# A change to a kernel

A Trainium2 kernel in Tile. Each change is traced through the code before it is run; then its result is given, and at the end why.

## The inputs

From the reference program:

~~~python
kernel_name = 'mk_conv_preact_d4_conv_nchw128_4a3cc7'
~~~

The reference program's inputs, by name, type and shape:

~~~text
x: float32 [8, 128, 64, 64]
L0_conv_conv_w: float32 [64, 64, 3, 3]
L0_conv_conv_b: float32 [64]
L0_conv_expand_w: float32 [64, 128]
L0_conv_concat_w: float32 [128, 64]
L0_conv_concat_b: float32 [64]
L0_conv_ln_g: float32 [64]
L0_conv_ln_b: float32 [64]
L0_conv_in_w: float32 [64, 256]
L0_conv_in_b: float32 [256]
L0_conv_conv1d_w: float32 [3, 128]
L0_conv_conv1d_b: float32 [128]
L0_conv_xproj_w: float32 [128, 36]
L0_conv_dt_w: float32 [4, 128]
L0_conv_dt_b: float32 [128]
L0_conv_A_log: float32 [128, 16]
L0_conv_D_ssm: float32 [128]
L0_conv_out_w: float32 [128, 64]
L0_conv_out_b: float32 [64]
L1_conv_w_down: float32 [128, 128, 9]
L1_conv_w_up: float32 [128, 128, 9]
L1_conv_w_right: float32 [128, 128, 9]
L1_conv_w_left: float32 [128, 128, 9]
L2_conv_w1: float32 [128, 128, 5, 1]
L2_conv_w3: float32 [128, 1, 3, 1]
L2_conv_w4: float32 [128, 3, 1, 8]
L3_conv_offset_w: float32 [27, 128, 3, 3]
L3_conv_offset_b: float32 [27]
L3_conv_dcn_w: float32 [128, 128, 3, 3]
L3_conv_dcn_b: float32 [128]
L3_conv_gamma: float32 [128]
L3_conv_beta: float32 [128]
~~~

## The kernel

This version passes the check below. Parts that the changes do not touch are left out, as marked.

~~~python
from contextlib import ExitStack
import numpy as np
import concourse.bass as bass
import concourse.tile as tile
from concourse import mybir
from concourse._compat import with_exitstack
from concourse.masks import make_identity
F32 = mybir.dt.float32
I32 = mybir.dt.int32
AF = mybir.ActivationFunctionType
ALU = mybir.AluOpType
PSUM = bass.MemoryType.PSUM
DRAM = bass.MemoryType.DRAM
P = 128
B, C, H, W = 8, 128, 64, 64
HW = H * W
NB2 = B // 2
GC, D, DI, N, R, KC = 64, 64, 128, 16, 4, 3
T = 512
TR = T // W
NCH = HW // T
KK = 9
SIDE = H + 3
DEEP = H + 4
NT = HW // P
@with_exitstack
def conv_preact_kernel(ctx: ExitStack, tc: tile.TileContext, a: dict, out: bass.AP):
    nc = tc.nc
    x_in = a["x"].rearrange("b c h w -> b c (h w)")
    y_out = out.rearrange("b c h w -> b c (h w)")
    const = ctx.enter_context(tc.tile_pool(name="const", bufs=1))
    dram = ctx.enter_context(tc.tile_pool(name="dram", bufs=1, space=DRAM))
    ident = const.tile([P, P], F32, name="ident")
    make_identity(nc, ident)
# ... lines 35 to 37 left out
    nc.gpsimd.affine_select(
        out=gview, in_=gview, pattern=[[-4, 32], [0, 4]], compare_op=ALU.is_ge,
        fill=0.0, base=0, channel_multiplier=1,
    )
    nc.gpsimd.affine_select(
        out=gview, in_=gview, pattern=[[4, 32], [0, 4]], compare_op=ALU.is_ge,
        fill=0.0, base=3, channel_multiplier=-1,
# ... lines 45 to 47 left out
    x1d = [dram.tile([C, HW], F32, name=f"x1d{b}") for b in range(B)]
    x2d = [dram.tile([C, HW], F32, name=f"x2d{b}") for b in range(B)]
    od = [dram.tile([C, HW], F32, name=f"od{b}") for b in range(B)]
    x3d = [dram.tile([C, HW], F32, name=f"x3d{b}") for b in range(B)]
    tables = [dram.tile([SIDE * DEEP, 2 * C], F32, name=f"table{b}") for b in range(B)]
    norm1 = const.tile([P, B, 2], F32, name="norm1")
    layer0(tc, a, ident, gmat, x_in, x1d, norm1)
    norm2 = {}
    with tc.tile_pool(name="x", bufs=1) as xp, tc.tile_pool(name="l1", bufs=2) as w2, tc.tile_pool(
        name="l1ps", bufs=4, space=PSUM
    ) as pp, tc.manual_schedule():
        X = [xp.tile([P, HW, NB2], F32, name=f"X{i}") for i in range(2)]
        for i in range(2):
            run(load_x(tc, w2, x1d, norm1, X[i], i))
        run(propagate(tc, a, w2, pp, X))
        for b in range(B):
            st = w2.tile([P, NCH, 6], F32, name="st2")
            run(residual(tc, w2, x1d, x2d, X[b // NB2], b, st))
            norm2[b] = group_norm(tc, w2, pp, gmat, eps, st, "ps_gn")
            keep = const.tile([P, 2], F32, name=f"norm2_{b}")
            for i in range(2):
                nc.vector.tensor_copy(keep[:, i : i + 1], norm2[b][i])
            norm2[b] = keep[:, 0:1], keep[:, 1:2]
    st = const.tile([P, B * NCH, 6], F32, name="bn_st")
    with tc.tile_pool(name="l2w", bufs=1) as wp, tc.tile_pool(name="l2", bufs=2) as w2, tc.tile_pool(
        name="l3", bufs=2) as w3, tc.tile_pool(name="l2ps", bufs=2, space=PSUM) as p2, tc.tile_pool(
        name="l3ps", bufs=3, space=PSUM
    ) as p3, tc.manual_schedule():
        two = Layer2(tc, a, ident, gmat, eps, x2d, x3d, tables, norm2, wp, w2, p2)
        three = Layer3(tc, a, ident, tables, od, st, wp, w3, p3)
        plans = {}
        for b in range(B):
            for when, what in two.plan(b).items():
                plans.setdefault(b * two.TICKS + when, []).extend(what)
        for n in range(min(plans), (B + 1) * two.TICKS):
            b, i = n // two.TICKS - 1, n % two.TICKS
            if b >= 0:
                three.tick(b, i, two.done[b])
            for f in plans.pop(n, ()):
                f()
        while three.late:
            three.tick()
    finish(tc, a, eps, od, x3d, y_out, st, const)
def layer0(tc, a, ident, gmat, x_in, x1d, norm1):
    nc = tc.nc
    CH = 2 * T
    CR = CH // W
    NCK = HW // CH
# ... lines 96 to 105 stand in the diff
                nc.sync.dma_start(t[sl], src)
            return t
        ALL, LO, HI = slice(0, P), slice(0, 64), slice(64, P)
        both = lambda src: ((LO, src), (HI, src))
        expand_t = load("expand_t", [P, D], (ALL, a["expand_t"]))
        concat_w = load("concat_w", [P, D], (ALL, a["concat_w"]))
        in_w = load("in_w", [P, 2 * DI], *both(a["in_w"]))
        xproj_w = load("xproj_w", [DI, R + 2 * N], (ALL, a["xproj_w"]))
        xdt_t = load("xdt_t", [R, DI], (slice(0, R), a["xdt_t"]))
        dt_w = load("dt_w", [R, DI], (slice(0, R), a["dt_w"]))
        concat_b = load("concat_b", [P, 1], *both(a["concat_b"]))
        ln_g = load("ln_g", [P, 1], *both(a["ln_g"]))
        ln_b = load("ln_b", [P, 1], *both(a["ln_b"]))
        in_b = load("in_b", [DI, 2], (ALL, a["in_b"]))
        c1_w = load("c1_w", [DI, KC], (ALL, a["conv1d_w"]))
        c1_rows = load("c1_rows", [P, KC * DI], (ALL, a["conv1d_rows"].to_broadcast([P, KC * DI])))
# ... lines 122 to 132 stand in the diff
            eps = wp.tile([P, 1], F32, name="eps0")
            nc.gpsimd.memset(eps, 1e-5)
            def ps_g(name):
                return pg.tile([P, T], F32, tag="g", name=name)
            avg = wp.tile([P, P], F32, name="avg")
            nc.gpsimd.memset(avg, 0.0)
            nc.gpsimd.memset(avg[LO, 0:D], 1.0 / D)
            nc.gpsimd.memset(avg[HI, D:P], 1.0 / D)
            ps = ps_g("ps_ec")
            nc.tensor.matmul(ps[LO, 0:D], lhsT=expand_t, rhs=concat_w, start=True, stop=True)
            ec = wp.tile([D, D], F32, name="ec")
            nc.vector.tensor_copy(ec, ps[LO, 0:D])
            row = wp.tile([D, 1], F32, name="row")
            nc.vector.reduce_sum(row, ec, axis=mybir.AxisListType.X)
            nc.vector.tensor_scalar_mul(row, row, -1.0 / D)
            ecc = wp.tile([D, D], F32, name="ecc")
            nc.vector.tensor_scalar_add(ecc, ec, row)
            ps = ps_g("ps_cb")
            nc.tensor.matmul(ps[:, 0:1], lhsT=avg, rhs=concat_b, start=True, stop=True)
            cbc = wp.tile([P, 1], F32, name="cbc")
            nc.vector.tensor_sub(cbc, concat_b, ps[:, 0:1])
            ps = ps_g("ps_ib")
            for i in range(2):
                nc.tensor.matmul(
                    ps[:, i : i + 1], lhsT=in_w[LO, i * DI : (i + 1) * DI], rhs=ln_b[LO], start=True, stop=True
                )
            nc.vector.tensor_add(in_b, in_b, ps[:, 0:2])
            nc.vector.tensor_scalar_mul(in_w, in_w, ln_g)
            w_k = wp.tile([P, KC, DI], F32, name="w_k")
            nc.vector.tensor_mul(
                w_k, c1_rows.rearrange("p (k i) -> p k i", i=DI), in_w[:, 0:DI].unsqueeze(1).to_broadcast([P, KC, DI])
            )
            b_xc = wp.tile([DI, KC], F32, name="b_xc")
            nc.vector.tensor_copy(b_xc[:, 0:1], c1_w[:, 2:3])
            for i in (1, 2):
                nc.vector.tensor_add(b_xc[:, i : i + 1], b_xc[:, i - 1 : i], c1_w[:, 2 - i : 3 - i])
            nc.vector.tensor_scalar(b_xc, b_xc, in_b[:, 0:1], c1_b, ALU.mult, ALU.add)
            ps = ps_g("ps_dt")
# ... lines 171 to 204 stand in the diff
                nc.tensor.matmul(ps[:, 0:1], lhsT=gmat, rhs=mv[:, 0:1], start=True, stop=True)
                nc.vector.tensor_copy(gm, ps[:, 0:1])
                dm = w2.tile([P, 3], F32, name=f"{name}_dm")
                nc.vector.tensor_sub(dm[:, 0:1], mv[:, 0:1], gm)
                nc.vector.scalar_tensor_tensor(
                    dm[:, 1:2], dm[:, 0:1], dm[:, 0:1], mv[:, 1:2], ALU.mult, ALU.add
                )
                ps = ps_g("ps_gv")
                nc.tensor.matmul(ps[:, 0:1], lhsT=gmat, rhs=dm[:, 1:2], start=True, stop=True)
                nc.vector.tensor_copy(dm[:, 2:3], ps[:, 0:1])
                return dm[:, 2:3]
            total = B * NCK
            norm0 = {}
            S = {}
            events = {}
            variances = []
            def logs(halves):
                for e, ln in halves:
                    nc.scalar.activation(ln, e, AF.Ln, bias=1.0)
                for v, _ in variances:
                    nc.scalar.activation(v, v, AF.Ln, bias=eps)
                nc.scalar.preload_act_table_set("exp_and_others")
                for v, rs in variances:
                    nc.scalar.activation(rs, v, AF.Exp, scale=-0.5)
                variances.clear()
            def at(when, what):
# ... lines 231 to 236 stand in the diff
                    at_next = lambda: nc.vector.bn_stats(st[:, i, :], xs)
                    return at_next
# ... lines 239 to 253 stand in the diff
                t0 = 16 * c
# ... lines 255 to 281 stand in the diff
                    nc.scalar.copy(s["sq"], ps)
                    variances.append((s["sq"], s["sq"]))
                def t_norm():
                    q = s["q"] = w2.tile([P, KC - 1 + T], F32, name="q")
                    if g == 0:
                        nc.gpsimd.memset(q[LO, 0 : KC - 1], 0.0)
                    nc.gpsimd.tensor_mul(q[:, KC - 1 :], s["tc"], s["sq"])
                def t_edge():
                    q = s["q"]
# ... lines 291 to 320 stand in the diff
                        s["rv"] = w2.tile([DI, 2, T], F32, name="rv", bufs=1)
                    ps = ps_g("ps_v")
                    nc.tensor.matmul(ps, lhsT=w_dt, rhs=s["xc"][:, h], start=True, stop=True)
                    nc.scalar.activation(s["e"][:, h], ps, AF.Abs, bias=dt_b)
                    nc.scalar.activation(s["rv"][:, h], ps, AF.Relu, bias=dt_b)
                def v_exp():
                    nc.scalar.activation(s["e"], s["e"], AF.Exp, scale=-1.0)
                def v_log():
                    s["ln"] = w2.tile([DI, 2, T], F32, name="ln", bufs=1)
# ... lines 330 to 359 stand in the diff
                        s["ps_c"] = ps_g("ps_c")
                        s["res"] = w2.tile([P, 2, T], F32, name="res")
                    for k in ks:
                        dy, dx = k // 3 - 1, k % 3 - 1
                        for h, sl in enumerate((HI, LO)):
                            q0 = r0 + 8 * h
                            o0, o1 = max(0, -(q0 + dy)), min(TR, H - q0 - dy)
                            c0, c1 = max(0, -dx), min(W, W - dx)
                            nc.tensor.matmul(
                                s["ps_c"].rearrange("p (r w) -> p r w", w=W)[sl, o0:o1, c0:c1],
                                lhsT=conv[HI, k, :],
                                rhs=s["xn"][HI, 1 + 8 * h + o0 + dy : 1 + 8 * h + o1 + dy, c0 + dx : c1 + dx],
                                start=(k == 4), stop=(k == taps[-1]),
                            )
                    if taps[-1] in ks:
                        for h, sl in enumerate((HI, LO)):
                            nc.scalar.activation(
# ... lines 377 to 389 stand in the diff
                    res = res.rearrange("p h t -> p (h t)")
                    nc.gpsimd.tensor_add(res, res, xr)
                    nc.sync.dma_start(x1d[b][:, g * CH : (g + 1) * CH], res)
                def out_stats():
                    if g == 0:
                        s["st"] = w2.tile([P, 8, 6], F32, name="st1")
                    else:
                        s["st"] = S[c - 1]["st"]
                    for h in range(2):
                        nc.vector.bn_stats(s["st"][:, 2 * g + h, :], s["res"][:, h])
                def out_norm():
                    mv = w2.tile([P, 2], F32, name="mv1")
                    nc.vector.bn_aggr(mv, s["st"].rearrange("p a s -> p (a s)"))
# ... lines 403 to 506 stand in the diff
                    step_decay(i + 2)
                if 0 <= i < n_steps:
                    step_scan(i)
                if 0 <= i - 1 < n_steps:
# ... lines 511 to 518 stand in the diff
        pass
def load_x(tc, pool, x1d, norm1, X, group):
    nc = tc.nc
    E = 2 * T
    for i in range(NB2):
        b = group * NB2 + i
        gm, rs = norm1[:, b, 0:1], norm1[:, b, 1:2]
        shift = pool.tile([P, 1], F32, name="shift")
        nc.vector.scalar_tensor_tensor(shift, gm, -1.0, rs, ALU.mult, ALU.mult)
        for s in range(0, HW, E):
            x = pool.tile([P, E], F32, name="x1_in", bufs=4)
            nc.sync.dma_start(x, x1d[b][:, s : s + E])
            nc.scalar.activation(X[:, s : s + E, i], x, AF.Identity, bias=shift, scale=rs)
        yield
def propagate(tc, a, wp, psum, X):
    nc = tc.nc
    K, PAD = 9, 4
    for name in ("w_down", "w_up", "w_right", "w_left"):
        w = wp.tile([P, K, P], F32, tag="w_dir", name=name, bufs=2)
        nc.sync.dma_start(w, a[name])
        if name in ("w_down", "w_up"):
            views = [v.rearrange("p (h w) b -> p h w b", w=W) for v in X]
        else:
            views = [v.rearrange("p (h w) b -> p w h b", w=W) for v in X]
        reverse = name in ("w_up", "w_left")
        for s in range(1, H):
            cur = H - 1 - s if reverse else s
            prev = cur + 1 if reverse else cur - 1
            for v in views:
                ps = psum.tile([P, W, NB2], F32, name="ps_l1")
                for k in [PAD] + [k for k in range(K) if k != PAD]:
                    c0, c1 = max(0, PAD - k), min(W, W + PAD - k)
                    nc.tensor.matmul(
                        ps[:, c0:c1, :],
                        lhsT=w[:, k, :],
                        rhs=v[:, prev, c0 + k - PAD : c1 + k - PAD, :],
                        start=(k == PAD),
                        stop=(k == K - 1),
                    )
                nc.vector.scalar_tensor_tensor(v[:, cur], ps, 0.0, v[:, cur], ALU.max, ALU.add)
                yield
def group_norm(tc, pool, psum, gmat, eps, st, tag):
    nc = tc.nc
    mv = pool.tile([P, 2], F32, name="gn_mv")
    nc.vector.bn_aggr(mv, st.rearrange("p a s -> p (a s)"))
    ps = psum.tile([P, T], F32, tag=tag, name="gn_ps")
    nc.tensor.matmul(ps[:, 0:1], lhsT=gmat, rhs=mv[:, 0:1], start=True, stop=True)
    n = pool.tile([P, 4], F32, name="gn", bufs=4)
    gm, rs, shift, dm = (n[:, i : i + 1] for i in range(4))
    nc.vector.tensor_copy(gm, ps[:, 0:1])
    nc.vector.tensor_sub(dm, mv[:, 0:1], gm)
    nc.vector.scalar_tensor_tensor(rs, dm, dm, mv[:, 1:2], ALU.mult, ALU.add)
    nc.tensor.matmul(ps[:, 1:2], lhsT=gmat, rhs=rs, start=True, stop=True)
    nc.scalar.activation(rs, ps[:, 1:2], AF.Sqrt, bias=eps)
    nc.vector.reciprocal(rs, rs)
    nc.vector.scalar_tensor_tensor(shift, gm, -1.0, rs, ALU.mult, ALU.mult)
    return rs, shift
def residual(tc, pool, x1d, x2d, X, b, st):
    nc = tc.nc
    for g in range(NCH):
        s = slice(g * T, (g + 1) * T)
# ... lines 580 to 584 left out
        nc.vector.bn_stats(st[:, g, :], x2)
        yield
class Layer2:
    TICKS = 96
    def __init__(self, tc, a, ident, gmat, eps, x2d, x3d, tables, norm2, wp, w2, pp):
        self.tc, self.ident, self.gmat, self.eps = tc, ident, gmat, eps
        self.x2d, self.x3d, self.tables, self.norm2 = x2d, x3d, tables, norm2
        self.w2, self.pp = w2, pp
# ... lines 593 to 600 left out
        for k in range(3):
            nc.vector.tensor_copy(
                self.w4[:, k, :].rearrange("p (i g) -> p i g", g=8),
                w4s[:, k, :].unsqueeze(1).to_broadcast([P, 16, 8]),
# ... lines 605 to 613 left out
        for half in range(2):
            sl = slice(half * 64, half * 64 + 64)
            nc.gpsimd.iota(
                base_i[sl, :, :, :, 0], pattern=[[2, NT], [1, 3], [0, 3]],
                base=half - 1, channel_multiplier=0,
            )
            nc.gpsimd.iota(
                base_i[sl, :, :, :, 1], pattern=[[0, NT], [0, 3], [1, 3]],
                base=-1, channel_multiplier=1,
            )
        self.base = wp.tile([P, NT, 2 * KK], F32, name="base")
        nc.vector.tensor_copy(self.base, base_i.rearrange("p t i j c -> p t (i j c)"))
        zero = wp.tile([DEEP, 4, C], F32, name="zero")
        nc.vector.memset(zero, 0.0)
        for b in range(B):
            tab = tables[b].rearrange("(x y) (s c) -> x y s c", y=DEEP, c=C)
# ... lines 630 to 633 left out
        self.x3h = wp.tile([P, H // 2 + 2, W], F32, name="x3h")
        nc.vector.memset(self.x3h, 0.0)
        edge = wp.tile([P, 1], F32, name="edge")
        nc.vector.tensor_add(edge, ident[:, W - 1 : W], ident[:, P - 1 : P])
        self.inside = wp.tile([P, 1], F32, name="inside")
        nc.vector.tensor_scalar(self.inside, edge, -1.0, 1.0, ALU.mult, ALU.add)
        self.done = {}
    def plan(self, b):
        nc, w2, pp = self.nc, self.w2, self.pp
        events = {}
        def at(when, f, *args):
            events.setdefault(when, []).append(lambda: f(*args))
        rows = lambda ap: ap.rearrange("p (r w) -> p r w", w=W)
        x2_rows, x3_rows = rows(self.x2d[b]), rows(self.x3d[b])
        S = {}
        def x2_load(g):
            lo, hi = max(0, g * TR - 1), min(H, g * TR + TR + 3)
            S["x2", g] = w2.tile([P, TR + 4, W], F32, name="x2", bufs=3)
            at_ = lo - (g * TR - 1)
            nc.sync.dma_start(S["x2", g][:, at_ : at_ + hi - lo, :], x2_rows[:, lo:hi, :])
            S["in", g] = lo, hi, at_
        def x2_norm(g):
            rs, shift = self.norm2[b]
            lo, hi, at_ = S["in", g]
            S["xn", g] = w2.tile([P, TR + 4, W], F32, name="xn2")
            sl = slice(at_, at_ + hi - lo)
            nc.scalar.activation(S["xn", g][:, sl, :], S["x2", g][:, sl, :], AF.Identity, bias=shift, scale=rs)
        def t1_product(g):
            r0 = g * TR
            first, last = (r0 + 1 if g else 0), min(H, r0 + TR + 1)
            t1 = S["t1", g] = w2.tile([P, TR + 2, W], F32, name="t1")
            if g == 0:
                nc.vector.memset(t1[:, 0, :], 0.0)
            else:
                nc.scalar.copy(t1[:, 0:2, :], S["t1", g - 1][:, TR : TR + 2, :])
            if last < r0 + TR + 1:
                nc.vector.memset(t1[:, TR + 1, :], 0.0)
            for a0, a1 in ([(0, 1)] if g == 0 else []) + [(r0 + 1, last)]:
                ps = pp.tile([P, TR, W], F32, tag="l2a", name="ps_t1")
                for k in (2, 0, 1, 3, 4):
# ... lines 674 to 676 left out
                    i0 = k - 2 - (r0 - 1)
                    nc.tensor.matmul(
                        ps[:, o0 - a0 : o1 - a0, :],
                        lhsT=self.w1[:, k, :],
                        rhs=S["xn", g][:, i0 + o0 : i0 + o1, :],
# ... lines 682 to 684 left out
                nc.scalar.copy(t1[:, a0 - r0 + 1 : a1 - r0 + 1, :], ps[:, 0 : a1 - a0, :])
        def t4_product(g):
            ps = S["t4", g] = pp.tile([P, TR, W], F32, tag="l2b", name="ps_t4", bufs=1)
            for k in (1, 0, 2):
                dx = 2 * (k - 1)
                c0, c1 = max(0, -dx), min(W, W - dx)
                nc.tensor.matmul(
                    ps[:, :, c0:c1],
                    lhsT=self.w4[:, k, :],
                    rhs=S["xn", g][:, 1 : 1 + TR, c0 + dx : c1 + dx],
# ... lines 695 to 697 left out
        def t3_start(g):
            acc = S["acc", g] = pp.tile([P, TR, W], F32, tag="l2a", name="ps_t3")
            nc.scalar.activation(acc, S["t1", g][:, 0:TR, :], AF.Identity, scale=self.w3[:, 0:1])
        def t3_gate(g):
            acc, t1, t4 = S["acc", g], S["t1", g], S["t4", g]
            nc.vector.scalar_tensor_tensor(acc, t1[:, 1 : 1 + TR, :], self.w3[:, 1:2], acc, ALU.mult, ALU.add)
            t3 = w2.tile([P, TR, W], F32, name="t3")
            nc.vector.scalar_tensor_tensor(t3, t1[:, 2 : 2 + TR, :], self.w3[:, 2:3], acc, ALU.mult, ALU.add)
# ... lines 706 to 709 left out
        def x3_stats(g):
            if g == 0:
                S["st"] = w2.tile([P, NCH, 6], F32, name="st3")
            nc.vector.bn_stats(S["st"][:, g, :], S["x3", g])
        def x3_norm_stats():
            S["n3"] = group_norm(self.tc, w2, pp, self.gmat, self.eps, S["st"], "l2a")
        HR = H // 2
        def x3_load(u):
            r0 = u * HR
            lo, hi = max(0, r0 - 1), min(H, r0 + HR + 1)
            S["x3h"] = self.x3h
            S["at"] = slice(lo - (r0 - 1), hi - (r0 - 1))
            nc.sync.dma_start(S["x3h"][:, S["at"], :], x3_rows[:, lo:hi, :])
        def x3_norm():
            rs, shift = S["n3"]
            v = S["x3h"][:, S["at"], :]
            nc.scalar.activation(v, v, AF.Identity, bias=shift, scale=rs)
        def tokens(u, g, slot):
            tab = self.tables[b].rearrange("(x y) (s c) -> x y s c", y=DEEP, c=C)
            x3 = S["x3h"].rearrange("p r w -> p (r w)")
            ps = pp.tile([P, 4, P], F32, tag="l2a", name="ps_tok")
            for j in range(4):
                at_ = (1 + 2 * (4 * g + j)) * W + slot
                nc.tensor.transpose(ps[:, j, :], x3[:, at_ : at_ + P], self.ident)
            if slot == 0:
                S["tok"] = w2.tile([P, 4, 2, C], F32, name="tok")
                nc.scalar.copy(S["tok"][:, :, 0, :], ps)
                return
            tok = S["tok"]
            nc.scalar.activation(tok[:, :, 1, :], ps, AF.Identity, scale=self.inside)
            for r in range(2):
                y0 = 2 + u * HR + 8 * g + r
                lo = r * W
                nc.sync.dma_start(
                    tab[2 : 2 + W, y0 : y0 + 7 : 2, :, :].rearrange("x y s c -> x y (s c)"),
                    tok[lo : lo + W].rearrange("p y s c -> p y (s c)"),
                )
                nc.sync.dma_start(tab[1:2, y0 : y0 + 7 : 2, 1, :], tok[lo : lo + 1, :, 0, :])
        def offsets(ks, u):
            if 4 in ks:
                S["off"] = pp.tile([P, TR, W], F32, tag="l2b", name="ps_off", bufs=1)
            for k in ks:
                dy, dx = k // 3 - 1, k % 3 - 1
                c0, c1 = max(0, -dx), min(W, W - dx)
                for j in range(4):
                    r0 = u * HR + j * TR
# ... lines 756 to 782 left out
        def positions():
# ... lines 784 to 786 left out
            S["mask"] = w2.tile([P, NT, KK], F32, name="mask", bufs=1)
# ... lines 788 to 805 left out
        def weights(dy):
            lo, hi = S["up"], S["pos"]
# ... lines 808 to 840 left out
class Layer3:
# ... lines 842 to 844 left out
        self.ident, self.tables, self.od, self.st = ident, tables, od, st
        self.w2, self.pp = w2, pp
# ... lines 847 to 882 left out
        ps = self.pp.tile([P, self.G3, P], F32, name="ps_s")
# ... lines 884 to 894 left out
        ps = self.pp.tile([P, N2], F32, name="ps_o", bufs=1)
# ... lines 896 to 900 left out
    def bias(self, b, t0, ps):
# ... lines 902 to 905 left out
        self.nc.scalar.activation(o, ps, AF.Identity, bias=self.dcn_b)
# ... lines 907 to 917 left out
def finish(tc, a, eps, od, x3d, y_out, st, wp):
# ... lines 919 to 924 left out
    mv = wp.tile([P, 2], F32, name="bn_mv")
# ... lines 926 to 930 left out
    with tc.tile_pool(name="l3e", bufs=4) as ep:
# ... lines 932 to 994 left out
~~~

## The check

Each version is built for the chip and then run in the instruction-level simulator with its race detector on. The run must end, and the outputs must be finite and agree with the reference within bounds. A version can fail by a data race, a semaphore race, a deadlock, NaN or inf, wrong values, a read of memory that it has not written, or a refusal by the build. The simulator fills memory that was never written with NaN and refuses most reads of bytes that still belong to an earlier tile. Tile gives a tile its slot at its first write; tiles of one tag take their slots in the order in which the code first writes them, while other ready work may be reordered; a deadlock over slots is found when the kernel is built. The race detector takes semaphore waits and drains, with what follows from them, as order. Queue order serves between TensorE's matmuls and transposes, except in the row-tile case below; on another engine it does not order a compute instruction's write after an earlier compute instruction's read, whatever the distance. It also counts as data races, when nothing orders them, two engines on one PSUM bank and 32-partition quadrant, reads included; two matmuls from different row tiles of one tiling mode into one bank and quadrant; and two Pool instructions in which different Q7 cores both read or both write the same 16 partitions, the cores being counted from each operand's start partition. A wait on an engine's compute instruction covers its earlier compute instructions. Most reads of SBUF or PSUM bytes last written under another tensor's name are refused, padding included.

## Change 1, to the kernel above

~~~diff
--- before.py
+++ after.py
@@ -96,10 +96,9 @@
     with ExitStack() as ctx:
         wp = ctx.enter_context(tc.tile_pool(name="l0w", bufs=1))
         w2 = ctx.enter_context(tc.tile_pool(name="l0", bufs=2))
-        pu = ctx.enter_context(tc.tile_pool(name="l0u", bufs=2, space=PSUM))
-        pdt = ctx.enter_context(tc.tile_pool(name="l0dt", bufs=1, space=PSUM))
+        pu = ctx.enter_context(tc.tile_pool(name="l0u", bufs=1, space=PSUM))
         py = ctx.enter_context(tc.tile_pool(name="l0y", bufs=1, space=PSUM))
-        pg = ctx.enter_context(tc.tile_pool(name="l0g", bufs=1, space=PSUM))
+        pg = ctx.enter_context(tc.tile_pool(name="l0g", bufs=2, space=PSUM))
         def load(name, shape, *parts):
             t = wp.tile(shape, F32, name=name)
             for sl, src in parts:
@@ -122,11 +121,16 @@
         c1_b = load("c1_b", [DI, 1], (ALL, a["conv1d_b"]))
         dt_b = load("dt_b", [DI, 1], (ALL, a["dt_b"]))
         d_ssm = load("d_ssm", [DI, 1], (ALL, a["D_ssm"]))
-        a_neg = load("a_neg", [DI, N], (ALL, a["A_log"]))
         conv = load("conv", [P, 9, GC], (HI, a["conv_w"]))
         out_w = load("out_w", [DI, D], (ALL, a["out_w"]))
         out_b = load("out_b", [P, 1], *both(a["out_b"]))
         conv_b = load("conv_b", [P, 1], *both(a["conv_b"]))
+        where_d = lambda q: 32 * (q % 4) + 16 * (q // 4)
+        a_neg = wp.tile([P, 8, 2], F32, name="a_neg")
+        for q in range(8):
+            d0 = where_d(q)
+            for k in range(2):
+                nc.sync.dma_start(a_neg[:, q, k : k + 1], a["A_log"][d0 : d0 + 16, 8 * k : 8 * k + 8].unsqueeze(2))
         with tc.manual_schedule():
             nc.scalar.preload_act_table_set("exp_and_others")
             nc.vector.tensor_add(out_b, out_b, concat_b)
@@ -171,34 +175,24 @@
             nc.tensor.matmul(ps[:, 0:DI], lhsT=xdt_t, rhs=dt_w, start=True, stop=True)
             w_dt = wp.tile([DI, DI], F32, name="w_dt")
             nc.vector.tensor_copy(w_dt, ps[:, 0:DI])
-            w_bc = wp.tile([DI, 2, 8, N], F32, name="w_bc")
+            w_bc = wp.tile([DI, 2, 2, 16, 8], F32, name="w_bc")
             for i in range(2):
-                nc.vector.tensor_copy(
-                    w_bc[:, i], xproj_w[:, R + i * N : R + (i + 1) * N].unsqueeze(1).to_broadcast([DI, 8, N])
-                )
+                for k in range(2):
+                    r0 = R + i * N + 8 * k
+                    nc.vector.tensor_copy(
+                        w_bc[:, i, k], xproj_w[:, r0 : r0 + 8].unsqueeze(1).to_broadcast([DI, 16, 8])
+                    )
             nc.scalar.activation(a_neg, a_neg, AF.Exp)
             nc.vector.tensor_scalar_mul(a_neg, a_neg, -1.0)
-            quad = wp.tile([P, 32], F32, name="quad")
-            nc.vector.tensor_copy(quad, ident[:, 0:32])
-            for j in range(1, 4):
-                nc.vector.tensor_add(quad, quad, ident[:, 32 * j : 32 * j + 32])
-            m_u = wp.tile([P, 4, 8, N], F32, name="m_u")
-            nc.vector.tensor_copy(
-                m_u, quad.rearrange("p (r d) -> p r d", d=8).unsqueeze(3).to_broadcast([P, 4, 8, N])
-            )
-            m_dt = wp.tile([P, 4, 8, N], F32, name="m_dt")
-            nc.vector.tensor_mul(
-                m_dt, m_u, a_neg.unsqueeze(1).unsqueeze(1).to_broadcast([P, 4, 8, N])
-            )
-            m_y = wp.tile([P, 4, 32], F32, name="m_y")
+            m_y = wp.tile([P, 2, 32], F32, name="m_y")
             nc.gpsimd.memset(m_y, 1.0)
             nc.gpsimd.affine_select(
-                out=m_y, in_=m_y, pattern=[[128, 4], [-16, 32]], compare_op=ALU.is_ge,
+                out=m_y, in_=m_y, pattern=[[128, 2], [-8, 32]], compare_op=ALU.is_ge,
                 fill=0.0, base=0, channel_multiplier=1,
             )
             nc.gpsimd.affine_select(
-                out=m_y, in_=m_y, pattern=[[-128, 4], [16, 32]], compare_op=ALU.is_ge,
-                fill=0.0, base=15, channel_multiplier=-1,
+                out=m_y, in_=m_y, pattern=[[-128, 2], [8, 32]], compare_op=ALU.is_ge,
+                fill=0.0, base=7, channel_multiplier=-1,
             )
             def norm_product(mv, gm, name):
                 ps = ps_g("ps_gn")
@@ -231,6 +225,7 @@
                 events.setdefault(when, []).append(what)
             def plan_stats(b, t0):
                 st = w2.tile([P, 8, 6], F32, name="st0")
+                n0 = norm0[b] = {}
                 def part(i):
                     xs = w2.tile([P, T], F32, name="x_st")
                     nc.sync.dma_start(xs, x_in[b][:, i * T : (i + 1) * T])
@@ -239,15 +234,28 @@
                 def done():
                     mv = w2.tile([P, 2], F32, name="mv0")
                     nc.vector.bn_aggr(mv, st.rearrange("p a s -> p (a s)"))
-                    gm = w2.tile([P, 1], F32, name="gm0")
-                    rs = w2.tile([P, 1], F32, name="rs0")
-                    variances.append((norm_product(mv, gm, "n0"), rs))
-                    norm0[b] = gm, rs
+                    n0["gm"] = w2.tile([P, 1], F32, name="gm0")
+                    n0["rs"] = w2.tile([P, 1], F32, name="rs0")
+                    variances.append((norm_product(mv, n0["gm"], "n0"), n0["rs"]))
+                def fold():
+                    gm, rs = n0["gm"], n0["rs"]
+                    n0["shift"] = w2.tile([P, 1], F32, name="shift0")
+                    nc.vector.scalar_tensor_tensor(n0["shift"], gm, -1.0, rs, ALU.mult, ALU.mult)
+                    for name, w, bias in (("ecc", ecc, cbc), ("ec", ec, out_b)):
+                        own = n0[name] = w2.tile([D, 2, D], F32, name=f"{name}_b")
+                        nc.vector.tensor_scalar_mul(own, w.unsqueeze(1).to_broadcast([D, 2, D]), rs[LO])
+                        ps = ps_g("ps_fold")
+                        nc.tensor.matmul(
+                            ps[:, 0:1], lhsT=own.rearrange("p i d -> p (i d)"), rhs=gm[LO], start=True, stop=True
+                        )
+                        n0[name, "b"] = w2.tile([P, 1], F32, name=f"{name}_bias")
+                        nc.vector.tensor_sub(n0[name, "b"], bias, ps[:, 0:1])
                 for i in range(8):
                     box = {}
                     at(t0 + 2 * i, lambda i=i, box=box: box.update(f=part(i)))
                     at(t0 + 2 * i + 3, lambda box=box: box["f"]())
                 at(t0 + 20, done)
+                at(t0 + 37, fold)
             def plan_chunk(c):
                 b, g = c // NCK, c % NCK
                 r0 = g * CR
@@ -255,27 +263,19 @@
                 s = S[c] = {}
                 lo, hi = max(0, r0 - 1), min(H, r0 + CR + 1)
                 first = lo - (r0 - 1)
-                n_rows = hi - lo
+                rows = slice(first, first + hi - lo)
                 def load_x():
-                    s["xr"] = w2.tile([P, CR + 2, W], F32, name="xr", bufs=4)
-                    nc.sync.dma_start(
-                        s["xr"][:, first : first + n_rows, :], x_in[b].rearrange("p (r w) -> p r w", w=W)[:, lo:hi, :]
-                    )
-                def normalize():
-                    gm, rs = norm0[b]
-                    s["xn"] = w2.tile([P, CR + 2, W], F32, name="xn", bufs=4)
-                    sl = slice(first, first + n_rows)
-                    nc.vector.tensor_scalar(s["xn"][:, sl, :], s["xr"][:, sl, :], gm, rs, ALU.subtract, ALU.mult)
-                def half_x(h, rows=LO):
-                    return s["xn"][rows, 1 + 8 * h : 9 + 8 * h, :].rearrange("p r w -> p (r w)")
+                    s["xf"] = w2.tile([D, 2, T], F32, name="xf")
+                    nc.sync.dma_start(s["xf"], x_in[b][LO, g * CH : (g + 1) * CH].rearrange("p (h t) -> p h t", h=2))
                 def t_product():
+                    n0 = norm0[b]
                     ps = ps_g("ps_t")
                     for h, sl in enumerate((LO, HI)):
-                        nc.tensor.matmul(ps[sl, :], lhsT=ecc, rhs=half_x(h), start=True, stop=True)
-                    s["tc"] = w2.tile([P, T], F32, name="tcen")
-                    s["sq"] = w2.tile([P, T], F32, name="sq")
-                    nc.scalar.activation(s["sq"], ps, AF.Square, bias=cbc)
-                    nc.scalar.activation(s["tc"], ps, AF.Identity, bias=cbc)
+                        nc.tensor.matmul(ps[sl, :], lhsT=n0["ecc"][:, 0, :], rhs=s["xf"][:, h], start=True, stop=True)
+                    s["tc"] = w2.tile([P, T], F32, name="tcen", bufs=1)
+                    s["sq"] = w2.tile([P, T], F32, name="sq", bufs=1)
+                    nc.scalar.activation(s["sq"], ps, AF.Square, bias=n0["ecc", "b"])
+                    nc.scalar.activation(s["tc"], ps, AF.Identity, bias=n0["ecc", "b"])
                 def t_var():
                     ps = ps_g("ps_var")
                     nc.tensor.matmul(ps, lhsT=avg, rhs=s["sq"], start=True, stop=True)
@@ -291,30 +291,31 @@
                     if g:
                         nc.scalar.copy(q[LO, 0 : KC - 1], S[c - 1]["q"][HI, T:])
                     nc.scalar.copy(q[HI, 0 : KC - 1], q[LO, T:])
-                def xs_product(h):
-                    q, sl = s["q"], (LO, HI)[h]
-                    if h == 0:
-                        s["xz"] = w2.tile([DI, 4, T], F32, name="xz", bufs=1)
-                    ps = ps_g("ps_x")
+                def xs_product():
+                    q = s["q"]
+                    s["act"] = w2.tile([DI, 4, T], F32, name="act")
+                    s["xc"], s["zs"] = s["act"][:, 0:2], s["act"][:, 2:4]
+                    ps = [ps_g("ps_x") for _ in range(2)]
                     for k in range(KC):
-                        nc.tensor.matmul(
-                            ps, lhsT=w_k[sl, k, :], rhs=q[sl, k : k + T], start=(k == 0), stop=(k == KC - 1)
-                        )
-                    edge = KC - 1 if g == 0 and h == 0 else 0
-                    x = s["xz"][:, h]
-                    nc.scalar.activation(x[:, edge:], ps[:, edge:], AF.Identity, bias=b_xc[:, 2:3])
-                    for i in range(edge):
-                        nc.scalar.activation(x[:, i : i + 1], ps[:, i : i + 1], AF.Identity, bias=b_xc[:, i : i + 1])
-                def z_product(h):
-                    q, sl = s["q"], (LO, HI)[h]
-                    ps = ps_g("ps_z")
-                    nc.tensor.matmul(ps, lhsT=in_w[sl, DI:], rhs=q[sl, KC - 1 :], start=True, stop=True)
-                    nc.scalar.activation(s["xz"][:, 2 + h], ps, AF.Identity, bias=in_b[:, 1:2])
-                def silu():
-                    act = w2.tile([DI, 4, T], F32, name="act", bufs=3)
-                    nc.scalar.activation(act, s["xz"], AF.Silu)
+                        for h, sl in enumerate((LO, HI)):
+                            nc.tensor.matmul(
+                                ps[h], lhsT=w_k[sl, k, :], rhs=q[sl, k : k + T], start=(k == 0), stop=(k == KC - 1)
+                            )
+                    for h in range(2):
+                        edge = KC - 1 if g == 0 and h == 0 else 0
+                        x = s["xc"][:, h]
+                        nc.scalar.activation(x[:, edge:], ps[h][:, edge:], AF.Silu, bias=b_xc[:, 2:3])
+                        for i in range(edge):
+                            nc.scalar.activation(x[:, i : i + 1], ps[h][:, i : i + 1], AF.Silu, bias=b_xc[:, i : i + 1])
                     nc.scalar.preload_act_table_set("exp_and_others")
-                    s["xc"], s["zs"] = act[:, 0:2], act[:, 2:4]
+                def z_product():
+                    q = s["q"]
+                    ps = [ps_g("ps_z") for _ in range(2)]
+                    for h, sl in enumerate((LO, HI)):
+                        nc.tensor.matmul(ps[h], lhsT=in_w[sl, DI:], rhs=q[sl, KC - 1 :], start=True, stop=True)
+                    for h in range(2):
+                        nc.scalar.activation(s["zs"][:, h], ps[h], AF.Silu, bias=in_b[:, 1:2])
+                    nc.scalar.preload_act_table_set("exp_and_others")
                 def v_product(h):
                     if h == 0:
                         s["e"] = w2.tile([DI, 2, T], F32, name="e", bufs=1)
@@ -330,30 +331,46 @@
                     logs([(s["e"], s["ln"])])
                 def v_round():
                     s["w"] = w2.tile([DI, 2, T], F32, name="w", bufs=1)
-                    nc.vector.tensor_scalar(s["w"], s["e"], 1.0, 1.0, ALU.add, ALU.subtract)
+                    nc.gpsimd.tensor_scalar(s["w"], s["e"], 1.0, 1.0, ALU.add, ALU.subtract)
+                    nc.gpsimd.tensor_sub(s["w"], s["e"], s["w"])
                 def v_sum(h):
                     if h == 0:
                         s["dt"] = w2.tile([DI, 2, T], F32, name="dt")
                         s["u"] = w2.tile([DI, 2, T], F32, name="u")
                     w, dt = s["w"][:, h], s["dt"][:, h]
-                    nc.gpsimd.tensor_sub(w, s["e"][:, h], w)
                     nc.gpsimd.tensor_add(w, w, s["ln"][:, h])
                     nc.gpsimd.tensor_add(dt, w, s["rv"][:, h])
                     nc.gpsimd.tensor_mul(s["u"][:, h], dt, s["xc"][:, h])
-                def bc_product(i, h):
-                    if i == 0:
-                        s["bc", h] = w2.tile([P, 2, T], F32, name="bc", bufs=3)
-                    ps = ps_g("ps_bc")
+                def b_product(h):
+                    s["B", h] = pu.tile([P, 2, T], F32, name="B_ps")
+                    for k in range(2):
+                        nc.tensor.matmul(
+                            s["B", h][:, k], lhsT=w_bc[:, 0, k].rearrange("p d n -> p (d n)"), rhs=s["xc"][:, h],
+                            start=True, stop=True,
+                        )
+                def c_product(h, k):
+                    if k == 0:
+                        s["C", h] = w2.tile([P, 2, T], F32, name="C", bufs=3)
+                    ps = ps_g("ps_C")
                     nc.tensor.matmul(
-                        ps, lhsT=w_bc[:, i].rearrange("p d n -> p (d n)"), rhs=s["xc"][:, h], start=True, stop=True
+                        ps, lhsT=w_bc[:, 1, k].rearrange("p d n -> p (d n)"), rhs=s["xc"][:, h], start=True, stop=True
                     )
-                    nc.scalar.copy(s["bc", h][:, i], ps)
+                    nc.scalar.copy(s["C", h][:, k], ps)
                 def y_gate(h):
                     y = s["y", h] = w2.tile([DI, T], F32, name="y", bufs=3)
                     nc.vector.scalar_tensor_tensor(y, s["xc"][:, h], d_ssm, s["ps_y", h], ALU.mult, ALU.add)
                 def y_mul(h):
                     y = s["y", h]
                     nc.gpsimd.tensor_mul(y, y, s["zs"][:, h])
+                def load_again():
+                    s["xr"] = w2.tile([P, CR + 2, W], F32, name="xr")
+                    nc.sync.dma_start(s["xr"][:, rows, :], x_in[b].rearrange("p (r w) -> p r w", w=W)[:, lo:hi, :])
+                def normalize():
+                    n0 = norm0[b]
+                    s["xn"] = w2.tile([P, CR + 2, W], F32, name="xn", bufs=1)
+                    nc.scalar.activation(
+                        s["xn"][HI, rows, :], s["xr"][HI, rows, :], AF.Identity, bias=n0["shift"][HI], scale=n0["rs"][HI]
+                    )
                 taps = [4] + [k for k in range(9) if k != 4]
                 def conv_taps(ks):
                     if 4 in ks:
@@ -377,13 +394,15 @@
                                 s["res"][HI, h], s["ps_c"][sl], AF.Relu, bias=conv_b[sl]
                             )
                 def y_product():
+                    n0 = norm0[b]
                     ps = ps_g("ps_o")
+                    x = s["xr"][LO, 1 : 1 + CR, :].rearrange("p (h r) w -> p h (r w)", h=2)
                     for h, sl in enumerate((LO, HI)):
-                        nc.tensor.matmul(ps[sl], lhsT=ec, rhs=half_x(h), start=True, stop=False)
+                        nc.tensor.matmul(ps[sl], lhsT=n0["ec"][:, 0, :], rhs=x[:, h], start=True, stop=False)
                     for h, sl in enumerate((LO, HI)):
                         nc.tensor.matmul(ps[sl], lhsT=out_w, rhs=s["y", h], start=False, stop=True)
                     for h, sl in enumerate((LO, HI)):
-                        nc.scalar.activation(s["res"][LO, h], ps[sl], AF.Relu, bias=out_b[sl])
+                        nc.scalar.activation(s["res"][LO, h], ps[sl], AF.Relu, bias=n0["ec", "b"][sl])
                 def out_add():
                     res = s["res"]
                     xr = s["xr"][:, 1 : 1 + CR, :].rearrange("p r w -> p (r w)")
@@ -403,104 +422,96 @@
                     variances.append((norm_product(mv, norm1[:, b, 0:1], "n1"), norm1[:, b, 1:2]))
                 def also(f, *args):
                     return lambda: f(*args)
-                at(t0 - 33, load_x)
-                at(t0 - 27, normalize)
-                at(t0 - 25, t_product)
-                at(t0 - 24, t_var)
+                at(t0 - 40, load_x)
+                at(t0 - 31, t_product)
+                at(t0 - 30, t_var)
                 if c == 0:
-                    at(t0 - 39, also(logs, []))
-                    at(t0 - 23, also(logs, []))
-                at(t0 - 21, t_norm)
-                at(t0 - 19, t_edge)
+                    at(t0 - 45, also(logs, []))
+                    at(t0 - 29, also(logs, []))
+                at(t0 - 27, t_norm)
+                at(t0 - 25, t_edge)
+                at(t0 - 22, xs_product)
+                at(t0 - 20, z_product)
                 for h in range(2):
-                    at(t0 - 16 + h, also(xs_product, h))
-                    at(t0 - 14 + h, also(z_product, h))
-                    at(t0 - 11 + h, also(v_product, h))
-                    at(t0 - 6 + 2 * h, also(v_sum, h))
-                    for i in range(2):
-                        at(t0 - 6 + 2 * h + i, also(bc_product, i, h))
-                    at(t0 + 10 + 8 * h, also(y_gate, h))
-                    at(t0 + 11 + 8 * h, also(y_mul, h))
-                at(t0 - 13, silu)
-                at(t0 - 10, v_exp)
-                at(t0 - 9, v_round)
-                at(t0 - 7, v_log)
-                at(t0 + 14, also(conv_taps, taps[0:5]))
-                at(t0 + 15, also(conv_taps, taps[5:9]))
-                at(t0 + 25, y_product)
-                at(t0 + 26, out_add)
-                at(t0 + 30, out_stats)
+                    at(t0 - 18 + h, also(v_product, h))
+                    at(t0 - 12 + 2 * h, also(v_sum, h))
+                    for k in range(2):
+                        at(t0 - 4 + 8 * h + k, also(c_product, h, k))
+                    at(t0 - 1 + 8 * h, also(b_product, h))
+                    at(t0 + 11 + 8 * h, also(y_gate, h))
+                    at(t0 + 12 + 8 * h, also(y_mul, h))
+                at(t0 - 16, v_exp)
+                at(t0 - 15, v_round)
+                at(t0 - 13, v_log)
+                at(t0 + 6, load_again)
+                at(t0 + 11, normalize)
+                for j in range(3):
+                    at(t0 + 13 + j, also(conv_taps, taps[3 * j : 3 * j + 3]))
+                at(t0 + 22, y_product)
+                at(t0 + 23, out_add)
+                at(t0 + 26, out_stats)
                 if g == NCK - 1:
-                    at(t0 + 36, out_norm)
+                    at(t0 + 32, out_norm)
             def where(i):
-                return i // 16, i // 8 % 2, i // 2 % 4, 2 * (i % 2)
+                return i // 16, i // 8 % 2, i % 8
             steps = {}
-            def spread(i, ps, mask, src):
-                c, h, r, j0 = where(i)
-                for j in (0, 1):
-                    q = slice(32 * (j0 + j), 32 * (j0 + j) + 32)
-                    nc.tensor.matmul(
-                        ps[:, j, :],
-                        lhsT=mask[q, r].rearrange("p d n -> p (d n)"),
-                        rhs=S[c][src][q, h, :],
-                        start=True, stop=True,
-                    )
-            def step_u(i):
-                steps[i]["bc"] = pu.tile([P, 2, T], F32, name="u_ps")
-                spread(i, steps[i]["bc"], m_u, "u")
-            def step_dt(i):
-                steps[i] = {"dt": pdt.tile([P, 2, T], F32, name="dt_ps")}
-                spread(i, steps[i]["dt"], m_dt, "dt")
+            def step_spread(i, name):
+                c, h, q = where(i)
+                d0 = where_d(q)
+                to = w2.tile([P, T], F32, name=f"{name}_s", bufs=4)
+                steps.setdefault(i, {})[name] = to
+                nc.sync.dma_start(to, S[c][name][d0 : d0 + 16, h].unsqueeze(1).to_broadcast([16, 8, T]))
             def step_decay(i):
+                c, h, q = where(i)
                 da = steps[i]["da"] = w2.tile([P, 2, T], F32, name="da", bufs=3)
-                nc.scalar.activation(da, steps[i]["dt"], AF.Exp)
+                for k in range(2):
+                    nc.scalar.activation(da[:, k], steps[i]["dt"], AF.Exp, scale=a_neg[:, q, k : k + 1])
             def step_scan(i):
-                c, h, r, j0 = where(i)
+                c, h, q = where(i)
                 s, st = S[c], steps[i]
-                if r == 0 and j0 == 0:
-                    s["carry", h] = w2.tile([P, 4, 4], F32, name="carry")
-                nc.vector.tensor_mul(
-                    st["bc"], st["bc"], s["bc", h][:, 0].unsqueeze(1).to_broadcast([P, 2, T])
-                )
-                hb = st["hb"] = w2.tile([P, 2, T], F32, name="hb", bufs=5)
-                for j in (0, 1):
+                if q == 0:
+                    s["carry", h] = w2.tile([P, 8, 2], F32, name="carry")
+                ub = pu.tile([P, 2, T], F32, name="ub_ps")
+                nc.vector.tensor_mul(ub, st["u"].unsqueeze(1).to_broadcast([P, 2, T]), s["B", h])
+                hb = st["hb"] = w2.tile([P, 2, T], F32, name="hb", bufs=2)
+                for k in (0, 1):
                     if h:
-                        start = s["carry", 0][:, r, j0 + j : j0 + j + 1]
+                        start = s["carry", 0][:, q, k : k + 1]
                     elif c % NCK:
-                        start = S[c - 1]["carry", 1][:, r, j0 + j : j0 + j + 1]
+                        start = S[c - 1]["carry", 1][:, q, k : k + 1]
                     else:
                         start = 0.0
-                    nc.vector.tensor_tensor_scan(
-                        hb[:, j, :], st["da"][:, j, :], st["bc"][:, j, :], start, ALU.mult, ALU.add
-                    )
+                    nc.vector.tensor_tensor_scan(hb[:, k, :], st["da"][:, k, :], ub[:, k, :], start, ALU.mult, ALU.add)
             def step_carry(i):
-                c, h, r, j0 = where(i)
-                nc.scalar.copy(S[c]["carry", h][:, r, j0 : j0 + 2], steps[i]["hb"][:, :, T - 1])
+                c, h, q = where(i)
+                nc.scalar.copy(S[c]["carry", h][:, q, :], steps[i]["hb"][:, :, T - 1])
             def step_weigh(i):
-                c, h, r, j0 = where(i)
-                hb = steps[i]["hb"]
-                nc.gpsimd.tensor_mul(hb, hb, S[c]["bc", h][:, 1].unsqueeze(1).to_broadcast([P, 2, T]))
+                c, h, q = where(i)
+                hc = steps[i]["hc"] = w2.tile([P, 2, T], F32, name="hc", bufs=4)
+                nc.gpsimd.tensor_mul(hc, steps[i]["hb"], S[c]["C", h])
             def round_sum(i):
-                c, h, r, _ = where(i)
-                if r == 0:
+                c, h, q = where(i)
+                if q == 0:
                     S[c]["ps_y", h] = py.tile([DI, T], F32, name="ps_y")
-                for j in range(4):
-                    nc.tensor.matmul(
-                        S[c]["ps_y", h][32 * j : 32 * j + 32, :],
-                        lhsT=m_y[:, r, :],
-                        rhs=steps[i + j // 2]["hb"][:, j % 2, :],
-                        start=(r == 0), stop=(r == 3),
-                    )
+                for k in range(2):
+                    for j in range(2):
+                        jj = (q + j) % 4
+                        nc.tensor.matmul(
+                            S[c]["ps_y", h][32 * jj : 32 * jj + 32, :],
+                            lhsT=m_y[:, q // 4, :],
+                            rhs=steps[i + j]["hc"][:, k, :],
+                            start=(q < 4 and k == 0), stop=(q >= 4 and k == 1),
+                        )
             n_steps = 16 * total
             for c in range(total):
                 plan_chunk(c)
                 if c % NCK == 0:
-                    plan_stats(c // NCK, 16 * c - 64)
+                    plan_stats(c // NCK, 16 * c - 80)
             for i in range(min(events), n_steps + 60):
-                if 0 <= i + 1 < n_steps:
-                    step_u(i + 1)
-                if 0 <= i + 2 < n_steps:
-                    step_dt(i + 2)
+                if 0 <= i + 5 < n_steps:
+                    step_spread(i + 5, "dt")
+                if 0 <= i + 3 < n_steps:
+                    step_spread(i + 3, "u")
                 if 0 <= i - 1 < n_steps:
                     step_carry(i - 1)
                 if 0 <= i + 2 < n_steps:
@@ -511,8 +522,8 @@
                     step_weigh(i - 1)
                 for what in events.pop(i, ()):
                     what()
-                if i % 2 and 0 <= i - 3 < n_steps:
-                    round_sum(i - 3)
+                if i % 2 == 0 and 0 <= i - 4 < n_steps:
+                    round_sum(i - 4)
             logs([])
 def run(thread):
     for _ in thread:
~~~

### Trace

1. Hunks in order.
 - Pools: `l0u` goes to one buffer, `l0dt` is removed, `l0g` goes to two.
 - Weights: `a_neg` becomes `[P, 8, 2]`, loaded by 16 DMAs; `w_bc` becomes `[DI,2,2,16,8]`; `m_y` is reshaped; `m_u` and `m_dt` go.
 - Statistics: `fold` at t0s+37 adds `shift0`, `ecc_b`, `ec_b` and two bias tiles.
 - Chunk: `xf` replaces the early `xr`/`xn`; `tcen`, `sq`, `xn` take one buffer; `act` loses `bufs=3`; Silu is taken straight from PSUM; `B_ps` lives in PSUM and `C` in SBUF; nearly every tick moves.
 - Steps: `dt` and `u` are spread by DMA; `hb` has 2 buffers, the new `hc` 4; `round_sum` moves to even ticks, i-4.

2. PSUM banks. `B_ps` and `ub_ps` are `[P, 2, T]` fp32, 4096 B or 2 banks each, so 4. `ps_y` takes 1 and tag `g` 2. The total of 7 is within 8.

3. Does `B_ps` with one buffer overwrite itself? `b_product(h)` runs at tick t0-1+8h, in the events, after `step_scan` of that tick. Step t0-1 is the last reader of the preceding B, and step t0 scans next tick. One buffer is enough.

4. New operands. `tensor_mul(ub, st["u"]..., s["B", h])` reads one PSUM tensor, and the scan reads `da` from SBUF and `ub` from PSUM. The Trainium skill's PSUM page allows VectorE one PSUM tensor input, so both are legal. Pool's new `tensor_scalar` and `hc` product touch SBUF only.

5. Indices. Partition p holds d = p//8 and n = p%8 in `a_neg`, `w_bc` and the spreads. `m_y` is one where 0 <= p + 128k - 8m <= 7, so m = p//8 + 16k with k = q//4. `where_d` gives q=0 → 0, q=4 → 16, q=7 → 112, which lies in quadrant 3, and `jj = (q + j) % 4` gives 3. For each quadrant, `start` falls at q<4, k=0 and `stop` at q>=4, k=1. The sums match.

6. Fold algebra. `own` has rows scaled by rs, and the bias is `bias - own^T gm`, so `own^T x + bias` equals the former product on the normalised x. For c=0, `done` is at -60, `logs` at -45, `fold` at -43 and `t_product` at -31. For later images `v_log` of chunk c-2 is at 16c-45. Writers precede readers.

7. Tag `g`, two slots. `xs_product` takes both at tick 10 mod 16, `z_product` both at 12. `ps_c` is open from 13 to 15; in that span come `c_product(0, 1)` at 13 and `v_product` at 14 and 15, one slot each. If slots come from a free pool, one always remains for them.

8. Step tiles. `dt_s` is written at tick s-5 and read at s-2; its fourth successor comes at s-1. `u_s` runs from s-3 to s, with successor s+1. `da` runs s-2 to s, three buffers. `hb` is written at s and read at s+1 by carry and weigh, before the scan's slot is needed again at s+2. `hc` is written at s+1 and read no later than s+4; its successor comes at s+5. All of these fit, several exactly.

9. Chunk tiles. `q` runs from t0-27 to t0-9 (the next chunk's `t_edge`); chunk c+2 writes at t0+5. `dt`/`u` run from t0-12 to t0+12; c+2 writes at t0+20. `e`, `ln`, `w`, `rv` end by t0-10 and are rewritten no sooner than t0-2. `xr` runs from t0+6 to t0+23; c+2 writes at t0+38. `xn` runs t0+11 to t0+15. These close.

10. `act`: how long does it live? `s["act"] = w2.tile([DI, 4, T], F32, name="act")` gives no `bufs`, so it takes the pool's 2. Its first write is the Silu in `xs_product` at t0-22. Its last reads are `y_gate(1)` at t0+11+8 = t0+19, through `s["xc"]`, and `y_mul(1)` at t0+20, through `s["zs"]`. That is 42 ticks with a new chunk every 16.

11. By hand for chunks 0, 1, 2: first writes at ticks -22, -6 and 10. Chunk 0's tile is read at 11 (`y_gate(0)`), 12, 19 and 20. The third tile's first write stands at tick 10, when both slots still belong to chunks 0 and 1. It must wait for chunk 0's `y_mul(1)` at tick 20. The removed code had its `silu` at t0-13 with `bufs=3`, so this situation did not arise.

12. Is that only a stall? The waiting instruction is a ScalarE activation. `step_decay(i + 2)` at ticks 11, 12 and 13 puts the `da` of steps 13, 14 and 15 on ScalarE behind it. Those steps feed scans 13 to 15, then `hc`, then `round_sum` at ticks 16 and 18, then `ps_y` for h=1, then `y_gate(1)` at 19. So ScalarE waits for a product that needs later ScalarE instructions. The Trainium skill's TensorE page calls the ScalarE queue strict FIFO, so the hardware cannot pass the blocked activation.

13. Could the scheduler move the decays ahead? The region is under `tc.manual_schedule()`, and the code spells out a tick order that the other tiles fit exactly, which points to issue in written order. Were reordering free there, the decays do not depend on `act` of chunk 2 and the stall would resolve. This is the one uncertainty in the finding.

14. Remaining places. `y_product` mixes a K=64 row tile with a K=128 product in one bank; these are different tiling modes, as before. The spread's source takes partitions from dim 0, with a step of 0 in the middle dim. The destination `[P, T]` against source `[16, 8, T]` has equal element counts; how the builder treats differing shapes is not shown.

15. Weighing. The slot cycle on `act` occurs on every run in written order, at the third chunk, and is found when the kernel is built. A shape refusal of the spread DMA is only possible. The arithmetic, PSUM banks and other lifetimes hold. The forecast is a deadlock over the `act` slots.

Verdict before the run: it deadlocks (chance of passing: 17 in 100).

### Result

The version deadlocked.

~~~text
DeadlockException: Deadlock detected!
Tile ps_C_757 (needed by I-758, InstMatmult from kernel.py::355) is waiting for a slot of tag 'g' of pool 'l0g' (bufs=2); all of that tag's slots are held by ps_x_706, ps_x_707.
Tile act_705 (needed by I-714, InstActivation from kernel.py::307) is waiting for a slot of tag 'act' (without tag= or offset=, a tile's tag is its name) of pool 'l0' (bufs=2); all of that tag's slots are held by act_321, act_399.
Tile dt_s_740 (needed by I-741, InstDMACopy from kernel.py::463) is waiting for a slot of tag 'dt_s' (without tag= or offset=, a tile's tag is its name) of pool 'l0' (bufs=4); all of that tag's slots are held by dt_s_653, dt_s_675, dt_s_690, dt_s_721.
Tile hb_750 (needed by I-751, InstTensorScalarPtr from kernel.py::484) is waiting for a slot of tag 'hb' (without tag= or offset=, a tile's tag is its name) of pool 'l0' (bufs=2); all of that tag's slots are held by hb_700, hb_731.
If the tiles on a line above must be live at the same time, raise bufs= for their tag or give some of them another tag.
  line 1003, in kernel: with tile.TileContext(nc) as tc:
~~~

## Trying a fix

Steps 10 to 12 found this fault: act_705, needed by I-714, waits while act_321 and act_399 hold both slots. The lines on ps_C_757, dt_s_740 and hb_750 are waits queued behind it. A third `act` buffer is needed.

~~~diff
--- before.py
+++ after.py
@@ -294,5 +294,5 @@
                 def xs_product():
                     q = s["q"]
-                    s["act"] = w2.tile([DI, 4, T], F32, name="act")
+                    s["act"] = w2.tile([DI, 4, T], F32, name="act", bufs=3)
                     s["xc"], s["zs"] = s["act"][:, 0:2], s["act"][:, 2:4]
                     ps = [ps_g("ps_x") for _ in range(2)]
~~~

With three slots, chunk c+3 first writes `act` at t0+26, after the last read at t0+20, so the wait ends in written order. The slot adds 8 KiB per partition; the tiles of pool `l0` then come to about 176,000 bytes, below roughly 178,000 before the change, so space should hold. The tight `dt_s`, `u_s`, `da` and `hc` lifetimes close by count. A race or wrong value hidden by the deadlock remains the main risk. Chance of passing: 82 in 100.

The patched version passed the check.

The run confirms that three `act` slots end the deadlock, and that no second fault hid behind it in the check; the patched version was not run on a chip. The patch cures the fault for the check, at the cost of 8 KiB per partition, and keeps the early Silu from PSUM. The byte totals of `l0` are sums by hand: the pass shows only that the tiles fit.

## Why change 1 failed

By the check's stated rule, a tile takes its slot at its first write, and tiles of one tag keep the order of the code. So the third `act` waits until all reads of the first are done.

Before the change the life ran from `silu` at t0-13 to `y_mul(1)` at t0+19, 32 ticks, and `bufs=3` covers 48. The change lengthened the life and dropped the third buffer together.

On a chip. The build stops while the instructions are being ordered, so no program exists and nothing reaches a chip.

The trace in hindsight. Steps 10 to 12 decided it and hold. Step 12 followed the `da` of steps 13 to 15; the message shows an earlier stall as well, scan 12 waiting for an `hb` slot, likely through `step_carry` of step 10 on ScalarE. The stall over `g` is a consequence, not a fault of step 7's count, since the patched version leaves that tag alone and passes. Step 13 left open whether decays could be moved ahead; the deadlock shows that no such move rescued the build. Step 14's doubt about the shapes of the spread DMA is settled too: the patched version keeps that DMA.

To carry over. When a change moves a tile's first write earlier in a hand-scheduled pipeline and drops its `bufs`, divide its span from first write to last read by the chunk period, and check whether the blocked writer shares an in-order engine with work that frees the slot.
